# A change to a kernel

A Trainium2 kernel in Tile. Each change is traced through the code before it is run; then its result is given, and at the end why.

## The inputs

The reference program's inputs, by name, type and shape:

~~~text
L0_attn_X: float32 [4, 512, 512]
L0_attn_ln_w: float32 [512]
L0_attn_ln_b: float32 [512]
L0_attn_W_in: float32 [512, 1536]
L0_attn_W_out: float32 [512, 512]
L0_ffn_gate_w: float32 [512, 64]
L0_ffn_bias: float32 [64]
L0_ffn_w_gate: float32 [64, 512, 192]
L0_ffn_w_up: float32 [64, 512, 192]
L0_ffn_w_down: float32 [64, 192, 512]
L0_ffn_ws_gate: float32 [512, 192]
L0_ffn_ws_up: float32 [512, 192]
L0_ffn_ws_down: float32 [192, 512]
~~~

## The kernel

This version passes the check below. Parts that the changes do not touch are left out, as marked.

~~~python
import math
from contextlib import ExitStack
import concourse.bass as bass
import concourse.tile as tile
from concourse import mybir
from concourse.masks import make_identity
from concourse._compat import with_exitstack
F32 = mybir.dt.float32
BF = mybir.dt.bfloat16
U32 = mybir.dt.uint32
I32 = mybir.dt.int32
AF = mybir.ActivationFunctionType
ALU = mybir.AluOpType
AX = mybir.AxisListType
P = 128
B, S, D = 4, 512, 512
T = B * S
NT = T // P
TPB = S // P
DC = D // P
H, DH = 16, 32
HG = P // DH
NC = H // HG
ROT = DH // 2
E, K, F = 64, 6, 192
G, KG = 8, 4
EG = E // G
FH = F // 2
CAP = 96
NEG, BIG = -3.0e38, 3.0e38
EPS = 1e-5
SA, SB = 12, 8
XW = D + E
WS, WX = 2, 3
FT = F // 3
GA = 6
LN2 = math.log(2.0)
W_SCALE = 0.25 * 2.5
class Pieces:
    def __init__(self):
        self.left, self.deferred, self.later = [], [], []
    def add(self, pieces):
        self.left.extend(pieces)
    def take(self):
        if self.left:
            self.left.pop(0)[1]()
    def short(self):
        if self.left and self.left[0][0] < 1.0:
            self.take()
    def long(self, keep=0):
        if sum(p[0] >= 1.0 for p in self.left) > keep:
            self.short()
            self.take()
    def flush(self, n=0):
        todo, self.deferred = self.deferred + self.later[:n], []
        del self.later[:n]
        for go in todo:
            go()
    def all(self):
        while self.left:
            self.take()
            self.flush()
        self.flush(len(self.later))
@with_exitstack
def macaron_kernel(ctx: ExitStack, tc: tile.TileContext, X, ln_w, ln_b, W_in, W_out, gate_w, bias,
                   w_gate, w_up, w_down, ws_gate, ws_up, ws_down, rope, out):
    nc = tc.nc
    X = X.flatten_outer_dims()
    out = out.flatten_outer_dims()
    const = ctx.enter_context(tc.tile_pool(name="const", bufs=1))
    small = ctx.enter_context(tc.tile_pool(name="small", bufs=4))
    xp = ctx.enter_context(tc.tile_pool(name="xp", bufs=1))
    late = ctx.enter_context(tc.tile_pool(name="late", bufs=1))
    wp = ctx.enter_context(tc.tile_pool(name="wp", bufs=WS))
    shelf = xp.tile([P, 9, D], F32, tag="shelf", name="shelf")
    def row_tile(t):
        return shelf[:, t, :] if t < 9 else xp.tile([P, D], F32, tag=f"x{t}", name=f"x{t}")
    dram = ctx.enter_context(tc.tile_pool(name="dram", bufs=1, space=bass.MemoryType.DRAM))
    gw = const.tile([P, DC, E], F32, name="gw")
    nc.scalar.dma_start(gw, gate_w.rearrange("(p c) e -> p c e", c=DC))
    bias_h = const.tile([P, E], F32, name="bias_h")
    nc.scalar.dma_start(bias_h, bias.partition_broadcast(P))
    nc.gpsimd.tensor_scalar(bias_h, bias_h, 0.5, None, ALU.add)
    wsgu = const.tile([P, 2, DC, F], F32, name="wsgu")
    wsd = const.tile([FH, 2, D], F32, name="wsd")
    lnw_b = const.tile([P, D], F32, name="lnw_b")
    lnb_b = const.tile([P, D], F32, name="lnb_b")
    rope_sb = const.tile([P, TPB, 2 * ROT], F32, name="rope_sb")
    ident = const.tile([P, P], F32, name="ident")
    make_identity(nc, ident)
    ones = const.tile([P, P], BF, name="ones")
    nc.gpsimd.memset(ones, 1.0)
    before = const.tile([P, P], BF, name="before")
    nc.gpsimd.affine_select(out=before, in_=ones, compare_op=ALU.is_gt, fill=0.0, base=0,
                            pattern=[[1, P]], channel_multiplier=-1)
    ones8 = const.tile([P, G, G], F32, name="ones8")
    nc.gpsimd.memset(ones8, 1.0)
    lower = const.tile([P, G, G], F32, name="lower")
    nc.gpsimd.affine_select(out=lower, in_=ones8, compare_op=ALU.is_gt, fill=0.0, base=0,
                            pattern=[[1, G], [-1, G]], channel_multiplier=0)
    digit_a = const.tile([P, SA, EG], BF, name="digit_a")
    nc.gpsimd.iota(digit_a, pattern=[[1, SA], [0, EG]], base=1, channel_multiplier=0,
                   allow_small_or_imprecise_dtypes=True)
    digit_b = const.tile([P, SB, EG], BF, name="digit_b")
    nc.gpsimd.iota(digit_b, pattern=[[1, SB], [0, EG]], base=0, channel_multiplier=0,
                   allow_small_or_imprecise_dtypes=True)
    part_1 = const.tile([P, 1], F32, name="part_1")
    nc.gpsimd.iota(part_1, pattern=[[0, 1]], base=1, channel_multiplier=1, allow_small_or_imprecise_dtypes=True)
    part_2 = const.tile([P, 1], F32, name="part_2")
    nc.gpsimd.iota(part_2, pattern=[[0, 1]], base=1 + P, channel_multiplier=1, allow_small_or_imprecise_dtypes=True)
    dump = const.tile([P, 1], F32, name="dump")
    nc.gpsimd.iota(dump, pattern=[[0, 1]], base=T + 1, channel_multiplier=1, allow_small_or_imprecise_dtypes=True)
    same = const.tile([CAP, EG], BF, name="same")
    sel = const.tile([CAP, SB, SA, SB], BF, name="sel")
    pick = const.tile([P, NC, P], F32, name="pick")
    with tc.tile_pool(name="once", bufs=1) as once:
        pick1 = once.tile([P, NC, P], F32, name="pick1")
# ... lines 118 to 123 left out
        eyes = once.tile([CAP, EG, SA], BF, name="eyes")
# ... lines 125 to 128 left out
        band = once.tile([CAP, SA], BF, name="band")
# ... lines 130 to 133 left out
    zero = const.tile([P, XW], F32, name="zero")
    nc.gpsimd.memset(zero, 0.0)
    def row_stats(rows, mv=None):
        mv = small.tile([P, len(rows), 2], F32, tag=f"mv{len(rows)}", name="mv") if mv is None else mv
        for i, r in enumerate(rows):
            st = small.tile([P, 6], F32, tag="st", name="st")
            nc.vector.bn_stats(st, r)
            nc.vector.bn_aggr(mv[:, i, :], st)
        return mv
    def rsqrt(v, n):
        c, rs = (small.tile([P, n], F32, tag=f"{t}{n}", name=t) for t in ("c", "rs"))
        half = small.tile([P, n], I32, tag=f"half{n}", name="half")
        nc.vector.tensor_single_scalar(half, v.bitcast(I32), 1, ALU.arith_shift_right)
        nc.vector.tensor_scalar(rs.bitcast(I32), half, -1.0, float(0x5f3759df), ALU.mult, ALU.add)
        for k in range(3):
            nc.vector.scalar_tensor_tensor(c, rs, -0.5, rs, ALU.mult, ALU.mult)
            nc.vector.tensor_mul(c, c, v)
            nc.vector.scalar_tensor_tensor(rs, c, 1.5, rs, ALU.add, ALU.mult)
            if k == 0:
                yield
        return rs
    def norm_stats(mv, n):
        v = small.tile([P, n], F32, tag=f"v{n}", name="v")
        nc.vector.tensor_scalar(v, mv[:, :, 1], EPS, None, ALU.add)
        return (yield from rsqrt(v, n))
    def both_stats(mv, n):
        v = small.tile([P, 2, n], F32, tag=f"vv{n}", name="vv")
        nc.vector.tensor_scalar(v[:, 0], mv[:, :, 1], EPS, None, ALU.add)
        nc.vector.tensor_scalar(v[:, 1], mv[:, :, 1], 1.0 + EPS, EPS * EPS, ALU.mult, ALU.add)
        return (yield from rsqrt(v.rearrange("p w n -> p (w n)"), 2 * n))
    def transposed(dst, src, n, w, rows, pool, copy):
        ps = pool.tile([P, 512], F32, tag="ps", name="ps_t")
        view = ps[:w, :n * rows].rearrange("p (c r) -> p c r", c=n)
        for c in range(n):
            nc.tensor.transpose(view[:, c, :], src[:, c * w:(c + 1) * w], ident[:rows, :rows])
        return copy(dst, view)
    def gate_up(bT, weights, rows, psum, pool, bufs):
        gu = psum.tile([P, 512], F32, tag="ps", name="gu")
        for c in range(DC):
            nc.tensor.matmul(gu[:rows, :2 * F].rearrange("p (w f) -> p w f", w=2),
                             lhsT=bT[:, c, :], rhs=weights[:, :, c, :], start=c == 0, stop=c == DC - 1)
        sg, h = pool(bufs)
        nc.scalar.activation(sg[:rows], gu[:rows, 0:F], AF.Tanh, scale=0.5)
        def products():
            nc.vector.scalar_tensor_tensor(sg[:rows], sg[:rows], 1.0, gu[:rows, 0:F], ALU.add, ALU.mult)
            nc.vector.tensor_mul(h[:rows], sg[:rows], gu[:rows, F:2 * F])
            return h
        return products
    xn_d = [dram.tile([T + P, XW], F32, tag=f"xn_d{i}", name=f"xn_d{i}") for i in range(2)]
    total = [[dram.tile([T + P, D], F32, tag=f"total{i}{j}", name=f"total{i}{j}") if (i, j) != (1, 0) else out
              for j in range(2)] for i in range(2)]
    def clear(layer, tiles):
        done = [nc.sync.dma_start(total[layer][1][t * P:(t + 1) * P, :], zero[:, :D]).ins for t in tiles]
        if NT in tiles:
            done.append(nc.sync.dma_start(xn_d[layer][T:T + P, :], zero).ins)
            if layer == 0:
                done.append(nc.sync.dma_start(total[layer][0][T:T + P, :], zero[:, :D]).ins)
                done += [nc.sync.dma_start(total[layer][0][t * P:(t + 1) * P, :], zero[:, :D]).ins
                         for t in range(NT - TPB, NT)]
        return done
    SENT = mybir.DependencyInfo(mybir.DependencyClass.Sync, mybir.DependencyReason.DATA)
    loaded = {}
    def load_pair(layer, n, extra):
        at = (n + (0 if layer else WS)) % (WS + WX + layer)
        if at == WS + WX:
            both = xp.tile([P, 9, D], F32, tag="shelf", name="w").rearrange("p k d -> p (k d)")
            gu, dn = both[:, :4 * DC * F], both[:, 4 * DC * F:]
        else:
            pool = extra if at >= WS else wp
            gu = pool.tile([P, 4 * DC * F], F32, tag="wgu", name="w")
            dn = pool.tile([P, 3 * D], F32, tag="wd", name="w")
        wg, wu = gu.rearrange("p (w t c f) -> w p t c f", w=2, t=2, c=DC)
        wd = dn.rearrange("p (k d) -> p k d", k=3)
        two = slice(2 * n, 2 * n + 2)
        loaded[layer, n] = (wg, wu, wd)
        return [lambda: nc.sync.dma_start(wg, w_gate[two].rearrange("t (p c) f -> p t c f", c=DC)),
                lambda: nc.sync.dma_start(wu, w_up[two].rearrange("t (p c) f -> p t c f", c=DC)),
                lambda: nc.sync.dma_start(wd, w_down[two].rearrange("t f d -> (t f) d").rearrange("(p k) d -> p k d", k=3))]
    def load_now(*args):
        for go in load_pair(*args):
            go()
    class Route:
        def __init__(self, layer):
            self.layer = layer
            self.before_g = const.tile([P, E], BF, tag=f"before{layer}", name="before_g")
            nc.vector.memset(self.before_g, 0.0)
            self.acc = const.tile([CAP, G, 2 * SB, EG], BF, tag="acc", name="acc")
            self.en = const.tile([CAP, E], U32, tag="en", name="en")
            self.stats, self.xn, self.xT, self.lgs, self.h, self.hT = {}, {}, {}, {}, {}, {}
            self.M, self.Ms, self.AV, self.late = {}, {}, {}, []
        def use(self, rp, psT, psM, xn_bufs, dig_bufs=1, last=False):
            self.rp, self.psT, self.psM, self.last = rp, psT, psM, last
            self.xn_bufs, self.dig_bufs, self.xp = xn_bufs, dig_bufs, (late, TPB)
        def begin(self, g, xs, tiles=range(TPB)):
            for _ in self.ready(g, row_stats([xs[i] for i in tiles]), tiles):
                pass
        def ready(self, g, mv, tiles=range(TPB)):
            n = len(tiles)
            rs = yield from norm_stats(mv, n)
            off = small.tile([P, n], F32, tag=f"off{n}", name="off")
            self.begun = nc.vector.scalar_tensor_tensor(off, mv[:, :, 0], -1.0, rs, ALU.mult, ALU.mult).ins
            for k, i in enumerate(tiles):
                self.stats[g, i] = rs[:, k:k + 1], off[:, k:k + 1]
        def row(self, g, xs, i):
            t = g * TPB + i
            xn = self.rp.tile([P, D], F32, tag="xn", name="xn", bufs=self.xn_bufs)
            rs, off = self.stats.pop((g, i))
            nc.scalar.activation(xn.rearrange("p (c q) -> p q c", c=DC), xs[i].rearrange("p (q c) -> p q c", c=DC),
                                 AF.Identity, scale=rs, bias=off)
            nc.sync.dma_start(xn_d[self.layer][t * P:(t + 1) * P, 0:D], xn)
            self.xn[g, i] = xn
        def turn(self, g, i):
            xT = self.xp[0].tile([P, DC, P], F32, tag="xT", name="xT", bufs=self.xp[1])
            transposed(xT, self.xn.pop((g, i)), DC, P, P, self.psT, nc.scalar.copy)
            self.xT[g, i] = xT
        def score(self, g, i):
            lg = self.psM.tile([P, 512], F32, tag="ps", name="lg")
            for c in range(DC):
                nc.tensor.matmul(lg[:, :E], lhsT=self.xT[g, i][:, c, :], rhs=gw[:, c, :],
                                 start=c == 0, stop=c == DC - 1)
            if g not in self.lgs:
                self.lgs[g] = self.rp.tile([P, TPB, E], F32, tag="lgs", name="lgs")
            nc.scalar.activation(self.lgs[g][:, i, :], lg[:, :E], AF.Tanh, scale=0.5)
        def choose(self, g):
            for _ in self.choices(g):
                pass
        def choices(self, g):
            rp, tanhs = self.rp, self.lgs[g]
            sb = rp.tile([P, TPB, E], F32, tag="sb", name="sb", bufs=1)
# ... lines 263 to 265 left out
            m1 = rp.tile([P, TPB * G, 4], F32, tag="m1", name="m1", bufs=1)
            m2 = rp.tile([P, TPB * G, 4], F32, tag="m2", name="m2", bufs=1)
            mt = rp.tile([P, TPB * G, 2], F32, tag="mt", name="mt", bufs=1)
# ... lines 269 to 276 left out
            grp = rp.tile([P, TPB, G], F32, tag="grp", name="grp")
# ... lines 278 to 280 left out
            gt = rp.tile([P, TPB, G, G], F32, tag="gt", name="gt", bufs=1)
            eq = rp.tile([P, TPB, G, G], F32, tag="eq", name="eq", bufs=1)
# ... lines 283 to 290 left out
            rank = rp.tile([P, TPB, G], F32, tag="rank", name="rank")
            nc.vector.tensor_reduce(rank, gt, AX.X, ALU.add)
            inn = rp.tile([P, TPB * G], F32, tag="inn", name="inn")
            off = rp.tile([P, TPB * G], F32, tag="off", name="off")
# ... lines 295 to 299 left out
            sx = rp.tile([P, TPB, E + 8 - K], F32, tag="gt", name="sx", bufs=1)
# ... lines 301 to 306 left out
            top = rp.tile([P, TPB, 8], F32, tag="top", name="top")
# ... lines 308 to 310 left out
            sy = rp.tile([P, TPB, E + 8 - K], F32, tag="eq", name="sy", bufs=1)
# ... lines 312 to 314 left out
            M = rp.tile([P, TPB, E], BF, tag="M", name="M", bufs=2 - self.layer)
            nc.vector.tensor_tensor(M, sx[:, :, :E], sy[:, :, :E], ALU.not_equal)
            Ms = rp.tile([P, TPB, E], BF, tag="Ms", name="Ms", bufs=2 - self.layer)
# ... lines 318 to 324 left out
            wt = rp.tile([P, TPB, E], F32, tag="sb", name="wt", bufs=1)
            nc.vector.scalar_tensor_tensor(wt, tanhs, 1.0, M, ALU.add, ALU.mult)
            den = rp.tile([P, TPB], F32, tag="den", name="den")
# ... lines 328 to 332 left out
        def count(self, g):
            rp, M, Ms = self.rp, self.M.pop(g), self.Ms.pop(g)
            pp = self.psM.tile([P, 512], F32, tag="ps", name="pp")
# ... lines 336 to 339 left out
            q = rp.tile([P, TPB, E], I32, tag="eq", name="q", bufs=1)
            nc.vector.tensor_copy(q, ppv)
            nc.vector.tensor_single_scalar(q, q, SB.bit_length() - 1, ALU.arith_shift_right)
            lo = rp.tile([P, TPB, E], BF, tag="lo", name="lo", bufs=1)
            nc.vector.scalar_tensor_tensor(lo, q, -float(SB), ppv, ALU.mult, ALU.add)
            nc.vector.scalar_tensor_tensor(M, ppv, float(CAP), M, ALU.is_lt, ALU.mult)
            hv = rp.tile([P, TPB, E], BF, tag="hv", name="hv", bufs=1)
            nc.vector.scalar_tensor_tensor(hv, q, 1.0, M, ALU.add, ALU.mult)
            self.hv, self.lo = hv, lo
        def digits(self, g, i):
            rp, n = self.rp, 2
            hi, lo = [t[:, i:i + n, :].rearrange("p t (g e) -> p (t g) e", g=G) for t in (self.hv, self.lo)]
            V = rp.tile([P, n * G, 2, SB * EG], BF, tag="V", name="V", bufs=self.dig_bufs)
            nc.vector.tensor_tensor(V[:, :, 1, :].rearrange("p t (b e) -> p t b e", b=SB),
                                    lo.unsqueeze(2).to_broadcast([P, n * G, SB, EG]),
                                    digit_b.unsqueeze(1).to_broadcast([P, n * G, SB, EG]), ALU.is_equal)
            A = rp.tile([P, n * G, SA, EG], BF, tag="A", name="A", bufs=self.dig_bufs)
            nc.vector.tensor_tensor(A, hi.unsqueeze(2).to_broadcast([P, n * G, SA, EG]),
                                    digit_a.unsqueeze(1).to_broadcast([P, n * G, SA, EG]), ALU.is_equal)
            self.AV[g, i] = A, V
        def tokens(self, g, i):
            V = self.AV[g, i][1]
            for j, part in enumerate((part_1, part_2)):
                r = slice(j * G, (j + 1) * G)
                nc.scalar.activation(V[:, r, 0, :], V[:, r, 1, :], AF.Copy, scale=part)
        def spread(self, g, i, psum=None):
            (A, V), n, h = self.AV.pop((g, i)), 2, G // 2
            for k in range(2):
                o = (psum or self.psM).tile([P, 512], F32, tag="ps", name="o")
                ov = o[:CAP].rearrange("p (g w e) -> p g w e", g=h, e=EG)
                for q in range(h):
                    for j in range(n):
                        r = j * G + k * h + q
                        nc.tensor.matmul(ov[:, q].rearrange("p w e -> p (w e)"),
                                         lhsT=A[:, r].rearrange("p a e -> p (a e)"),
                                         rhs=V[:, r].rearrange("p w b -> p (w b)"), start=j == 0, stop=j == n - 1)
                to, pair = self.acc[:, k * h:(k + 1) * h], (g * TPB + i) // n
                index_o, which_o = ov[:, :, :SB], ov[:, :, SB:]
                index, which = to[:, :, :SB], to[:, :, SB:]
                if pair == 0:
                    nc.vector.tensor_copy(index, index_o)
                    nc.vector.memset(which, 0.0)
                else:
                    nc.vector.tensor_tensor(index, index_o, index, ALU.add)
                    nc.vector.scalar_tensor_tensor(which, which_o, float(pair), which, ALU.mult, ALU.add)
        def finish(self, psum=None):
            Z = self.rp.tile([CAP, 2, SB, G, EG], BF, tag="Z", name="Z", bufs=1)
            nc.vector.tensor_tensor(Z.rearrange("p v b g e -> p (v b) g e"), self.acc.rearrange("p g w e -> p w g e"),
                                    same.unsqueeze(1).unsqueeze(1).to_broadcast([CAP, 2 * SB, G, EG]), ALU.mult)
            ps = (psum or self.psM).tile([P, 512], F32, tag="ps", name="slots")
            for b in range(SB):
                nc.tensor.matmul(ps[:CAP, :2 * E].rearrange("p (v e) -> p v e", v=2),
                                 lhsT=sel[:, b].rearrange("p a b -> p (a b)"),
                                 rhs=Z[:, :, b].rearrange("p v g e -> p v (g e)"), start=b == 0, stop=b == SB - 1)
            pt = self.rp.tile([CAP, 2, E], F32, tag="pt", name="pt", bufs=1)
            nc.vector.tensor_copy(pt, ps[:CAP, :2 * E].rearrange("p (v e) -> p v e", v=2))
            none = self.rp.tile([CAP, E], F32, tag="none", name="none", bufs=1)
            nc.vector.tensor_scalar(none, pt[:, 0], 0.0, dump[:CAP], ALU.is_equal, ALU.mult)
            nc.vector.scalar_tensor_tensor(pt[:, 0], pt[:, 1], float(2 * P), pt[:, 0], ALU.mult, ALU.add)
            nc.vector.scalar_tensor_tensor(self.en, pt[:, 0], -1.0, none, ALU.add, ALU.add)
        def gate(self, g, i, bufs=None):
            self.h[g, i] = gate_up(self.xT.pop((g, i)), wsgu, P, self.psM, self.hidden, bufs)
            if bufs is None:
                self.product(g, i)
        def hidden(self, bufs):
            if self.last:
                both = late.tile([P, DC, P], F32, tag="xT", name="sg", bufs=TPB).rearrange("p c q -> p (c q)")
                return both[:, :F], both[:, F:2 * F]
            both = late.tile([P, 2, F], F32, tag="sg", name="sg")
            return both[:, 0, :], both[:, 1, :]
        def product(self, g, i):
            self.h[g, i] = self.h[g, i]()
        def turn_h(self, g, i):
            if self.last:
                hT = late.tile([P, DC, P], F32, tag="xT", name="hT", bufs=TPB)[:FH, 0:2, :]
            else:
                hT = late.tile([FH, 2, P], F32, tag="hT", name="hT")
            transposed(hT, self.h.pop((g, i)), 2, FH, P, self.psT, nc.scalar.copy)
            self.hT[g, i] = hT
        def down(self, g, xs, i, store=True):
            t = g * TPB + i
            so = self.psM.tile([P, 512], F32, tag="ps", name="so")
            hT = self.hT.pop((g, i))
            for c in range(2):
                nc.tensor.matmul(so, lhsT=hT[:, c, :], rhs=wsd[:, c, :], start=c == 0, stop=c == 1)
            nc.vector.scalar_tensor_tensor(xs[i], so, 0.25, xs[i], ALU.mult, ALU.add)
            if store:
                self.late.append((total[self.layer][0][t * P:(t + 1) * P, :], xs[i]))
        def store(self):
            for to, tile_ in self.late:
                nc.sync.dma_start(to, tile_)
            self.late = []
    def experts(layer, en, extra, psA, psB, psD, also):
        with ExitStack() as s:
            ep = s.enter_context(tc.tile_pool(name=f"ep{layer}", bufs=2))
            rows = {}
            def load_rows(e):
                xr = ep.tile([CAP, XW], F32, tag="xr", name="xr", bufs=GA + 5)
                nc.gpsimd.indirect_dma_start(
                    out=xr, out_offset=None, in_=xn_d[layer],
                    in_offset=bass.IndirectOffsetOnAxis(ap=en[:, e:e + 1], axis=0))
                rows[e] = xr
            bTs, hTs = {}, {}
            def turn(e):
                bTs[e] = ep.tile([P, DC, CAP], F32, tag="bT", name="bT", bufs=4)
                transposed(bTs[e], rows[e], DC, P, CAP, psA, nc.vector.tensor_copy)
            def hidden(n):
                wg, wu, _ = loaded[layer, n]
                xa, xb = bTs.pop(2 * n), bTs.pop(2 * n + 1)
                both = []
                for w in (wg, wu):
                    ps = psB.tile([P, 512], F32, tag="ps", name="gu")
                    both.append(ps[:, :3 * CAP])
                    g = both[-1].rearrange("p (k r) -> p k r", k=3)
                    for k in range(3):
                        for c in range(DC):
                            for t, x in enumerate((xa, xb)):
                                nc.tensor.matmul(g[t * FT:(t + 1) * FT, k, :], lhsT=w[:, t, c, k::3], rhs=x[:, c, :],
                                                 start=c == 0, stop=c == DC - 1)
                sg = ep.tile([P, 3 * CAP], F32, tag="sg", name="sg")
                hT = ep.tile([P, 3, CAP], F32, tag="hT", name="hT")
                nc.scalar.activation(sg, both[0], AF.Tanh, scale=0.5)
                nc.vector.scalar_tensor_tensor(sg, sg, 1.0, both[0], ALU.add, ALU.mult)
                nc.vector.tensor_mul(hT.rearrange("p k r -> p (k r)"), sg, both[1])
                hTs[n] = hT
            def down(n):
                wd, hT = loaded.pop((layer, n))[2], hTs.pop(n)
                eos = [psD.tile([P, 512], F32, tag="ps", name="eo") for _ in range(2)]
                for c in range(3):
                    for k in range(2):
                        r = slice(k * FT, (k + 1) * FT)
                        nc.tensor.matmul(eos[k][:CAP], lhsT=hT[r, c, :], rhs=wd[r, c, :], start=c == 0, stop=c == 2)
                for k in range(2):
                    e = 2 * n + k
                    ob = ep.tile([CAP, D], F32, tag="ob", name="ob", bufs=4)
                    nc.scalar.activation(ob, eos[k][:CAP], AF.Copy, scale=rows.pop(e)[:, D + e:D + e + 1])
                    nc.gpsimd.indirect_dma_start(
                        out=total[layer][k], in_=ob, in_offset=None,
                        out_offset=bass.IndirectOffsetOnAxis(ap=en[:, e:e + 1], axis=0),
                        compute_op=ALU.add, **(dict(bounds_check=T - 1, oob_is_err=False) if layer and not k else {}))
            for e in range(GA):
                load_rows(e)
            turn(0)
            turn(1)
            for n in range(E // 2 + 1):
# ... lines 485 to 489 left out
                if n < E // 2:
                    hidden(n)
                    if n + WS + WX + layer < E // 2:
                        *gates, below = load_pair(layer, n + WS + WX + layer, extra)
                        for go in gates:
                            go()
                if n > 0:
                    down(n - 1)
                    for go in lasts:
                        go()
                lasts = [below] if n + WS + WX + layer < E // 2 else []
                also(n)
    ctx.enter_context(tc.manual_schedule(engines={mybir.EngineType.PE}))
    xas = {}
    def load(b, i, op=None):
        rows = slice((b * TPB + i) * P, (b * TPB + i + 1) * P)
        if b < B - 1:
            x = row_tile(b * TPB + i)
            nc.sync.dma_start(x, total[0][0][rows, :])
            xas.setdefault(b, []).append(x)
        x = xas[b][i]
        if b == 0:
            odd = op.tile([P, 2, S], F32, tag="pT", name="odd")[:, 0, :]
            nc.sync.dma_start(odd, total[0][1][rows, :])
            return odd
        for k in range(1 if b < B - 1 else 0, 2):
            nc.gpsimd.dma_start(x, total[0][k][rows, :], accum_op=ALU.add, max_dma_last_dim=D)
    win, chunks = [], []
    def load_win(k):
        if k == 0:
            for _ in range(WS):
                for tag, n in (("wgu", 6), ("wd", 3)):
                    slot = wp.tile([P, n * D], F32, tag=tag, name="w").rearrange("p (c f) -> p c f", c=n)
                    chunks.extend((slot, c) for c in range(n))
        src = (W_out if k == 3 else W_in[:, k * D:(k + 1) * D]).rearrange("(c p) f -> p c f", p=P)
        mine = chunks[k * DC:(k + 1) * DC]
        win.append([slot[:, c, :] for slot, c in mine])
        c = 0
        while c < DC:
            n = sum(other is mine[c][0] for other, _ in mine[c:])
            slot, at = mine[c]
            nc.sync.dma_start(slot[:, at:at + n, :], src[:, c:c + n, :])
            c += n
    with ExitStack() as s:
        extra = s.enter_context(tc.tile_pool(name="wx0", bufs=WX))
        psA = s.enter_context(tc.tile_pool(name="psA", bufs=2, space=bass.MemoryType.PSUM))
        psB = s.enter_context(tc.tile_pool(name="psB", bufs=2, space=bass.MemoryType.PSUM))
        psD = s.enter_context(tc.tile_pool(name="psD", bufs=4, space=bass.MemoryType.PSUM))
        with ExitStack() as f:
            rp = f.enter_context(tc.tile_pool(name="rp0", bufs=2))
            f.enter_context(tc.manual_schedule(engines={mybir.EngineType.SP}))
            xs = []
            for t in range(NT):
# ... lines 543 to 545 left out
                if i == 0:
                    xs.append([])
                xs[g].append(x)
                if t == TPB - 1:
                    nc.sync.dma_start(wsgu[:, 0], ws_gate.rearrange("(p c) f -> p c f", c=DC))
# ... lines 551 to 553 left out
            route.use(rp, psA, psD, 2)
            route.xp = rp, 2 * TPB
            route.begin(0, xs[0])
            for t in range(2 * TPB + 1):
# ... lines 558 to 571 left out
            rest = [go for n in range(WS + WX) for go in load_pair(0, n, extra)]
# ... lines 573 to 576 left out
            def some(n):
                for todo in (rest, more):
                    for _ in range(min(n, len(todo))):
                        todo.pop(0)()
            def spread(g, i):
                route.tokens(g, i)
                route.spread(g, i)
                if i == 0:
                    route.digits(g, 2)
            def count(g):
                route.count(g)
                route.digits(g, 0)
# ... lines 589 to 592 left out
            for g in range(B - 1):
                ahead = g + 2 if g + 2 < B else None
                if ahead:
                    route.row(ahead, xs[ahead], 0)
                if g + 2 == B - 1:
                    route.xp = late, TPB
                for i in range(TPB + 1):
                    if i > 0:
                        route.turn_h(g, i - 1)
                    if i < TPB:
                        route.gate(g, i)
# ... lines 604 to 609 left out
                    if step:
                        step()
                    route.store()
                    some(1)
                    if i > 0:
                        route.down(g, xs[g], i - 1)
            route.finish()
            route.store()
            some(len(more))
        def also(n):
            for k in range(2 * n - E + 6, 2 * n - E + 8):
                if 0 <= k < 3:
                    load_win(k)
        experts(0, route.en, extra, psA, psB, psD, also)
    with ExitStack() as s:
        qp = s.enter_context(tc.tile_pool(name="qp", bufs=2))
        op = s.enter_context(tc.tile_pool(name="op", bufs=4))
        vp = s.enter_context(tc.tile_pool(name="vp", bufs=2))
        ap = s.enter_context(tc.tile_pool(name="ap", bufs=2))
        rp = s.enter_context(tc.tile_pool(name="rp1", bufs=1))
        psS = s.enter_context(tc.tile_pool(name="psS", bufs=3, space=bass.MemoryType.PSUM))
        psT = s.enter_context(tc.tile_pool(name="psT", bufs=2, space=bass.MemoryType.PSUM))
        s.enter_context(tc.manual_schedule(engines={mybir.EngineType.Activation, mybir.EngineType.DVE}))
        route = Route(1)
        route.use(rp, psT, psT, 2)
        class Banks:
            def tile(self, shape, dtype, tag, name):
                return psS.tile([P, 2, S], F32, tag="sc", name=name)[:, 0, :]
        nmq = qp.tile([P, TPB, P], F32, name="nmq", bufs=1)
        nmv = nmq.rearrange("p q (j r) -> p q j r", j=HG)
        xas[B - 1] = xs[B - 1]
        xs, stats, qT, kT, v, nmT, keyed = xas, {}, {}, {}, {}, {}, {}
        work = Pieces()
        def places(b):
            qT[b] = qp.tile([P, DC, S], F32, tag="qT", name="qT")
            kT[b] = qp.tile([P, DC, S], F32, tag="kT", name="kT")
            v[b] = vp.tile([P, TPB, D], F32, tag="v", name="v")
        def first(b, mv, tiles=range(TPB)):
            n = len(tiles)
            rs = yield from both_stats(mv, n)
            off, up = (small.tile([P, n], F32, tag=f"{t}{n}", name=t) for t in ("foff", "up"))
            nc.vector.scalar_tensor_tensor(off, mv[:, :, 0], -1.0, rs[:, 0:n], ALU.mult, ALU.mult)
            nc.vector.tensor_scalar(up, rs[:, 0:n], 1.0, None, ALU.add)
            for k, i in enumerate(tiles):
                stats[b, i] = mv[:, k, 0:1], rs[:, n + k:n + k + 1], off[:, k:k + 1], up[:, k:k + 1]
        def stat_later(b, mv, i):
            work.later.append(lambda: row_stats([xs[b][i]], mv[:, i:i + 1, :]))
        def steps_later(steps):
            work.later.extend([lambda: next(steps, None)] * 2)
        def summed(b):
            mv = small.tile([P, TPB, 2], F32, tag="mv4", name="mv")
            for i in range(TPB):
                stat_later(b, mv, i)
            steps_later(first(b, mv))
        def qkv(b):
            lns, lTs, qks = {}, {}, {}
            def row(i):
# ... lines 667 to 680 left out
                lns[i] = ap.tile([P, D], F32, tag="row", name="ln", bufs=1)
                nc.vector.scalar_tensor_tensor(lns[i], xs[b][i], m, lnw_b, ALU.subtract, ALU.mult)
                nc.vector.scalar_tensor_tensor(lns[i], lns[i], rr, lnb_b, ALU.mult, ALU.add)
            def turn(i):
                lTs[i] = ap.tile([P, DC, P], F32, tag="lT", name="lT")
                transposed(lTs[i], lns.pop(i), DC, P, P, psT, nc.scalar.copy)
            def proj(i, n):
                if n == 0 and i + 1 < TPB:
                    row(i + 1)
                pq = psT.tile([P, 512], F32, tag="ps", name="pq")
# ... lines 691 to 696 left out
                qk = ap.tile([P, H, DH], F32, tag="qk", name="qk")
                rt = ap.tile([P, H, ROT], F32, tag="rt", name="rt")
# ... lines 699 to 701 left out
            def turned(i, qk, rt):
                cosb = rope_sb[:, i, 0:ROT].unsqueeze(1).to_broadcast([P, H, ROT])
                sinb = rope_sb[:, i, ROT:2 * ROT]
                for o in range(2):
                    nc.vector.tensor_tensor(
                        rt[:, :, o:ROT:2], qk[:, :, 1 - o:ROT:2],
                        sinb[:, o:ROT:2].unsqueeze(1).to_broadcast([P, H, ROT // 2]), ALU.mult)
                nc.vector.tensor_tensor(qk[:, :, 0:ROT], qk[:, :, 0:ROT], cosb, ALU.mult)
                nc.vector.tensor_add(qk[:, :, 0:ROT], qk[:, :, 0:ROT], rt)
            def heads(i, n):
                to = (qT, kT)[n][b][:, :, i * P:(i + 1) * P]
                if n == 0:
                    transposed(to, qks.pop((i, n)), DC, P, P, psT, lambda d, f: nc.scalar.activation(
                        d, f, AF.Copy, scale=1.0 / math.sqrt(DH)))
                else:
                    keyed[b] = transposed(to, qks.pop((i, n)), DC, P, P, psT, nc.scalar.copy).ins
                    _, _, off, up = stats[b, i]
                    nc.scalar.activation(xs[b][i], xs[b][i], AF.Identity, scale=up, bias=off)
            pieces = [(0.1, lambda: row(0)), (0.5, lambda: turn(0))]
            for i in range(TPB):
# ... lines 722 to 726 left out
                pieces.append((0.5, lambda i=i: heads(i, 0)))
                pieces.append((0.5, lambda i=i: heads(i, 1)))
            return pieces
        def project(b):
            mv = small.tile([P, TPB, 2], F32, tag="mv4", name="mv")
            def part(q):
                po = psT.tile([P, 512], F32, tag="ps", name="po")
                for c in range(NC):
                    nc.tensor.matmul(po, lhsT=qT[b][:, c, q * P:(q + 1) * P], rhs=win[3][c],
                                     start=c == 0, stop=c == NC - 1)
                nc.vector.tensor_add(xs[b][q], xs[b][q], po)
                if b < B - 1:
                    stat_later(b, mv, q)
                    if q == TPB - 1:
                        steps_later(route.ready(b, mv))
            return [(3.4, lambda q=q: part(q)) for q in range(TPB)]
        def early_rows(b):
            def part(i):
                while (b, i) not in route.stats:
                    work.flush(1)
                route.row(b, xs[b], i)
            return [(0.1, lambda i=i: part(i)) for i in range(2)]
        rest = (1.0, lambda: None)
        def scored(b, chosen):
            def part(i):
                route.score(b, i)
                if i + 2 < TPB:
                    route.row(b, xs[b], i + 2)
                if i == TPB - 1:
                    steps = route.choices(b)
                    chosen.append(lambda: next(steps, None))
                    work.later[:0] = chosen * 7
            pieces = [(0.5, lambda: route.turn(b, 0)), rest]
            for i in range(TPB):
                if i + 1 < TPB:
                    pieces.append((0.5, lambda i=i: route.turn(b, i + 1)))
                pieces.append((1.4, lambda i=i: part(i)))
            return pieces
        def gated(b):
            def part(i):
                route.store()
                if i > 0:
                    route.down(b, xs[b], i - 1)
                route.gate(b, i)
            pieces = []
            for i in range(TPB):
                if i > 0:
                    pieces.append((0.3, lambda i=i: route.turn_h(b, i - 1)))
                pieces.append((4.3, lambda i=i: part(i)))
            return pieces
        def queued(b, chosen):
            def last():
                route.down(b, xs[b], TPB - 1)
                while work.later and work.later[0] in chosen:
                    work.flush(1)
                route.store()
                route.count(b)
            def digits(i):
                if i > 0:
                    route.spread(b, i - 2)
                route.digits(b, i)
            pieces = [(0.3, lambda: route.turn_h(b, TPB - 1)), (1.7, last)]
            for i in (0, 2):
                pieces += [(0.6, lambda i=i: digits(i)), (1.0, lambda i=i: route.tokens(b, i)), rest]
            pieces.append((0.6, lambda: route.spread(b, 2)))
            return pieces
        def sums(b, pieces, keep):
            sm = vp.tile([P, TPB, HG, NC], F32, tag="sm", name="sm", bufs=1)
            def logs(r):
                n = r.stop - r.start
                y, t = (vp.tile([P, TPB, HG, NC], F32, tag=f"log{k}", name=f"log{k}", bufs=1)[:, :, :, 0:n] for k in "yt")
                x, out = sm[:, :, :, r], nmv[:, :, :, r]
                nc.vector.tensor_scalar(y, x.bitcast(I32), LN2 / 2 ** 23, (0.043 - 127.0) * LN2, ALU.mult, ALU.add)
                nc.scalar.activation(t, y, AF.Exp, scale=-1.0)
                yield
                nc.vector.tensor_tensor(t, t, x, ALU.mult)
                nc.vector.scalar_tensor_tensor(y, t, -1.0, y, ALU.add, ALU.add)
                nc.vector.tensor_tensor(out, out, y, ALU.subtract)
                nc.scalar.activation(t, y, AF.Exp, scale=-1.0)
                yield
                nc.vector.tensor_tensor(t, t, x, ALU.mult)
                nc.vector.scalar_tensor_tensor(out, out, 1.0, t, ALU.add, ALU.subtract)
            first = logs(slice(0, NC - 1))
            for c in range(NC):
                for q in range(TPB):
                    if c == NC - 1 and q > 0:
                        next(first, None)
                    if (c, q) == (NC - 1, TPB - 1):
                        rows_of_sums(b, qp, "nmT")
                    scs = [psS.tile([P, 2, S], F32, tag="sc", name="sc") for _ in range(2)]
                    for j in range(HG):
                        rows = slice(j * DH, (j + 1) * DH)
                        nc.tensor.matmul(scs[j // 2][:, j % 2, :], lhsT=qT[b][rows, c, q * P:(q + 1) * P],
                                         rhs=kT[b][rows, c, :], start=True, stop=True)
                    for pair in range(2):
                        nc.vector.tensor_reduce(nmv[:, q, 2 * pair:2 * pair + 2, c], scs[pair], AX.X, ALU.max,
                                                negate=True)
                    pieces.flush(1)
                    pieces.short()
                    for j in range(HG):
                        nc.scalar.activation(scs[j // 2][:, j % 2, :], scs[j // 2][:, j % 2, :], AF.Exp,
                                             bias=nmq[:, q, j * DH + c:j * DH + c + 1],
                                             accum_out=sm[:, q, j, c:c + 1])
                    pieces.long(keep)
            return logs(slice(NC - 1, NC))
        def rows_of_sums(b, pool, tag):
            nmT.setdefault(b, []).append(pool.tile([P, S], F32, tag=tag, name="nmT", bufs=1))
            ps = psT.tile([P, 512], F32, tag="ps", name="ps_m")
            for q in range(TPB):
                nc.tensor.transpose(ps[:, q * P:(q + 1) * P], nmq[:, q, :], ident)
            nc.scalar.copy(nmT[b][-1], ps)
        def context(b, pieces, room, logs):
            cx = {}
            def scores(c, kt):
                scs = [psS.tile([P, 2, S], F32, tag="sc", name="sct") for _ in range(2)]
                for j in range(HG):
                    rows = slice(j * DH, (j + 1) * DH)
                    nc.tensor.matmul(scs[j // 2][:, j % 2, :], lhsT=kT[b][rows, c, kt * P:(kt + 1) * P],
                                     rhs=qT[b][rows, c, :], start=True, stop=False)
                for j in range(HG):
                    rows = slice(j * DH, j * DH + NC)
                    nc.tensor.matmul(scs[j // 2][:, j % 2, :], lhsT=pick[rows, c, :],
                                     rhs=nmT[b][c // (NC - 1)][rows, :], start=False, stop=True)
                return scs
            def exps(scs):
                pTs = [op.tile([P, 2, S], F32, tag="pT", name="pT") for _ in range(2)]
                for pair in range(2):
                    nc.scalar.activation(pTs[pair], scs[pair], AF.Exp)
                return pTs
            def values(c, kt, pTs):
                if kt == 0:
                    if room:
                        cx[c] = psT.tile([P, 512], F32, tag="ps", name="cx")
                    elif c % 2 == 0:
                        both = psS.tile([P, 2, S], F32, tag="sc", name="cx")
                        cx[c], cx[c + 1] = both[:, 0, :], both[:, 1, :]
                for j in range(HG):
                    h = c * HG + j
                    nc.tensor.matmul(cx[c][j * DH:(j + 1) * DH, :], lhsT=v[b][:, kt, h * DH:(h + 1) * DH],
                                     rhs=pTs[j // 2][:, j % 2, :], start=kt == 0, stop=kt == TPB - 1)
                if kt == TPB - 1:
                    nc.vector.tensor_copy(qT[b][:, c, :], cx.pop(c))
            held = None
            for c in range(NC):
                for kt in range(TPB):
                    scs = scores(c, kt)
                    if c == 0 and kt > 0:
                        next(logs, None)
                    if (c, kt) == (1, 0):
                        rows_of_sums(b, ap, "row")
                    pieces.short()
                    pTs = exps(scs)
                    if held is not None:
                        values(*held)
                    pieces.long()
                    pieces.flush(2)
                    held = (c, kt, pTs)
            values(*held)
        pieces, following = qkv(0), qkv(1)
# ... lines 886 to 888 left out
        for i in range(TPB + 1):
# ... lines 890 to 893 left out
            if i > 0:
                route0.turn_h(B - 1, i - 1)
                route0.down(B - 1, xs[B - 1], i - 1, False)
        nc.vector.memset(nmq, 0.0)
        places(0)
        places(1)
        work.add(pieces)
        done = 0
        while work.left:
            work.take()
            done += 1
            if done == len(pieces) // 3:
                summed(1)
            work.flush(1)
        work.add(following)
        for ins in clear(1, range(NT + 1)):
            tc.add_manual_dep(ins, keyed[0].name, SENT, reason="behind the loads of the sums")
        chosen = []
        for b in range(B):
            if b > 0:
                pieces = project(b - 1)
                if b + 1 < B:
                    places(b + 1)
                    following = qkv(b + 1)
                    pieces.insert(3, following.pop(0))
                    work.add(pieces + following[:-5] + early_rows(b - 1) + following[-5:])
                else:
                    work.add(pieces + [rest, rest] + early_rows(b - 1) + scored(b - 1, chosen) + gated(b - 1))
            logs = sums(b, work, 2)
            work.all()
            if b + 2 == B:
                load_now(1, 0, None)
            if b + 1 == B:
                load_now(1, WS + WX, None)
            if b == 0:
                summed(2)
                summed(3)
            elif b < B - 1:
                chosen = []
                work.add(scored(b - 1, chosen) + gated(b - 1) + queued(b - 1, chosen))
            else:
                work.add([rest, rest] + queued(b - 1, chosen))
            context(b, work, b in (0, B - 1), logs)
            work.all()
            chosen = []
        for k, p in enumerate(project(B - 1)):
            p[1]()
            if k > 0:
                route.begin(B - 1, xs[B - 1], (0, 1) if k == 1 else (k,))
        load_now(1, 1, None)
    with ExitStack() as s:
        extra = s.enter_context(tc.tile_pool(name="wx1", bufs=WX))
        for n in range(WS, WS + WX):
            load_now(1, n, extra)
        psA = s.enter_context(tc.tile_pool(name="psA1", bufs=2, space=bass.MemoryType.PSUM))
        psB = s.enter_context(tc.tile_pool(name="psB1", bufs=2, space=bass.MemoryType.PSUM))
        psD = s.enter_context(tc.tile_pool(name="psD1", bufs=4, space=bass.MemoryType.PSUM))
        with ExitStack() as f:
            g = B - 1
            route.use(f.enter_context(tc.tile_pool(name="rp2", bufs=1)), psA, psD, TPB, 2, True)
# ... lines 954 to 968 left out
            route.count(g)
            route.store()
            for i in (0, 2):
                route.digits(g, i)
# ... lines 973 to 977 left out
            for i in range(TPB):
                route.product(g, i)
                route.turn_h(g, i)
                if i > 0:
                    route.down(g, xs[g], i - 1)
            route.down(g, xs[g], TPB - 1)
            route.store()
        experts(1, route.en, extra, psA, psB, psD, lambda n: None)
        for t in range(NT):
            rows = slice(t * P, (t + 1) * P)
            nc.gpsimd.dma_start(out[rows, :], total[1][1][rows, :], accum_op=ALU.add, max_dma_last_dim=D)
_INS = ['L0_attn_X', 'L0_attn_ln_w', 'L0_attn_ln_b', 'L0_attn_W_in', 'L0_attn_W_out', 'L0_ffn_gate_w',
        'L0_ffn_bias', 'L0_ffn_w_gate', 'L0_ffn_w_up', 'L0_ffn_w_down', 'L0_ffn_ws_gate', 'L0_ffn_ws_up',
        'L0_ffn_ws_down']
def _rope_table():
    import numpy as np
    f = np.float32
    inv = f(1.0) / np.power(f(10000.0), np.arange(0, ROT, 2, dtype=f) / f(ROT)).astype(f)
    ang = np.arange(S, dtype=f)[:, None] * inv[None, :]
    cos, sin = np.repeat(np.cos(ang), 2, axis=1), np.repeat(np.sin(ang), 2, axis=1)
    sin[:, 0::2] *= f(-1.0)
    return np.ascontiguousarray(np.concatenate([cos, sin], axis=1).astype(f))
def kernel(**inputs):
    import numpy as _np
# ... lines 1002 to 1009 left out
    for name, a in given.items():
        arrays[f"in_{name}_dram"] = a
        args.append(nc.dram_tensor(f"in_{name}_dram", a.shape, _mybir.dt.from_np(a.dtype), kind="ExternalInput").ap())
    args.append(nc.dram_tensor("out_0_dram", (B, S, D), _mybir.dt.float32, kind="ExternalOutput").ap())
    with _tile.TileContext(nc) as tc:
        macaron_kernel(tc, *args)
    r = _run(nc, [arrays], core_ids=[0])
    return r.results[0]["out_0_dram"]
~~~

## The check

Each version is built for the chip and then run in the instruction-level simulator with its race detector on. The run must end, and the outputs must be finite and agree with the reference within bounds. A version can fail by a data race, a semaphore race, a deadlock, NaN or inf, wrong values, a read of memory that it has not written, or a refusal by the build. The simulator fills memory that was never written with NaN and refuses most reads of bytes that still belong to an earlier tile. Tile gives a tile its slot at its first write; tiles of one tag take their slots in the order in which the code first writes them, while other ready work may be reordered; a deadlock over slots is found when the kernel is built.

## Change 1, to the kernel above

~~~diff
--- before.py
+++ after.py
@@ -194,7 +194,7 @@
     SENT = mybir.DependencyInfo(mybir.DependencyClass.Sync, mybir.DependencyReason.DATA)
     loaded = {}
     def load_pair(layer, n, extra):
-        at = (n + (0 if layer else WS)) % (WS + WX + layer)
+        at = (n + (0 if layer else WS)) % (WS + WX + 1)
         if at == WS + WX:
             both = xp.tile([P, 9, D], F32, tag="shelf", name="w").rearrange("p k d -> p (k d)")
             gu, dn = both[:, :4 * DC * F], both[:, 4 * DC * F:]
@@ -489,15 +489,15 @@
                     turn(2 * n + 3)
                 if n < E // 2:
                     hidden(n)
-                    if n + WS + WX + layer < E // 2:
-                        *gates, below = load_pair(layer, n + WS + WX + layer, extra)
+                    if n + WS + WX + 1 < E // 2:
+                        *gates, below = load_pair(layer, n + WS + WX + 1, extra)
                         for go in gates:
                             go()
                 if n > 0:
                     down(n - 1)
                     for go in lasts:
                         go()
-                lasts = [below] if n + WS + WX + layer < E // 2 else []
+                lasts = [below] if n + WS + WX + 1 < E // 2 else []
                 also(n)
     ctx.enter_context(tc.manual_schedule(engines={mybir.EngineType.PE}))
     xas = {}
@@ -569,7 +569,7 @@
                         with tc.issue_after(route.begun):
                             route.begin(later, xs[later])
                     route.choose(0)
-            rest = [go for n in range(WS + WX) for go in load_pair(0, n, extra)]
+            rest = [go for n in (0, 1, 2, 4, 5) for go in load_pair(0, n, extra)]
             more = [lambda t=t: clear(0, (t,)) for t in range(NT + 1)]
             more += [lambda: nc.sync.dma_start(rope_sb, rope.rearrange("(i p) c -> p i c", p=P)),
                      lambda: nc.sync.dma_start(lnw_b, ln_w.partition_broadcast(P)),
@@ -616,6 +616,7 @@
             route.finish()
             route.store()
             some(len(more))
+            load_now(0, 3, extra)
         def also(n):
             for k in range(2 * n - E + 6, 2 * n - E + 8):
                 if 0 <= k < 3:
@@ -762,21 +763,23 @@
                     pieces.append((0.5, lambda i=i: route.turn(b, i + 1)))
                 pieces.append((1.4, lambda i=i: part(i)))
             return pieces
-        def gated(b):
+        def gated(b, tiles=range(TPB)):
             def part(i):
                 route.store()
                 if i > 0:
                     route.down(b, xs[b], i - 1)
                 route.gate(b, i)
+            def last():
+                route.down(b, xs[b], TPB - 1)
+                route.store()
             pieces = []
-            for i in range(TPB):
+            for i in tiles:
                 if i > 0:
                     pieces.append((0.3, lambda i=i: route.turn_h(b, i - 1)))
                 pieces.append((4.3, lambda i=i: part(i)))
-            return pieces
+            return pieces + ([(0.3, lambda: route.turn_h(b, TPB - 1)), (1.7, last)] if TPB - 1 in tiles else [])
         def queued(b, chosen):
             def last():
-                route.down(b, xs[b], TPB - 1)
                 while work.later and work.later[0] in chosen:
                     work.flush(1)
                 route.store()
@@ -785,7 +788,7 @@
                 if i > 0:
                     route.spread(b, i - 2)
                 route.digits(b, i)
-            pieces = [(0.3, lambda: route.turn_h(b, TPB - 1)), (1.7, last)]
+            pieces = [(1.0, last)]
             for i in (0, 2):
                 pieces += [(0.6, lambda i=i: digits(i)), (1.0, lambda i=i: route.tokens(b, i)), rest]
             pieces.append((0.6, lambda: route.spread(b, 2)))
@@ -918,7 +921,7 @@
                     pieces.insert(3, following.pop(0))
                     work.add(pieces + following[:-5] + early_rows(b - 1) + following[-5:])
                 else:
-                    work.add(pieces + [rest, rest] + early_rows(b - 1) + scored(b - 1, chosen) + gated(b - 1))
+                    work.add(pieces + gated(b - 2, (2, 3)) + early_rows(b - 1) + scored(b - 1, chosen) + gated(b - 1))
             logs = sums(b, work, 2)
             work.all()
             if b + 2 == B:
@@ -930,7 +933,7 @@
                 summed(3)
             elif b < B - 1:
                 chosen = []
-                work.add(scored(b - 1, chosen) + gated(b - 1) + queued(b - 1, chosen))
+                work.add(scored(b - 1, chosen) + gated(b - 1, range(TPB if b == 1 else 2)) + queued(b - 1, chosen))
             else:
                 work.add([rest, rest] + queued(b - 1, chosen))
             context(b, work, b in (0, B - 1), logs)
@@ -977,10 +980,11 @@
             route.finish(psB)
             for i in range(TPB):
                 route.product(g, i)
-                route.turn_h(g, i)
+            for i in range(TPB + 1):
+                if i < TPB:
+                    route.turn_h(g, i)
                 if i > 0:
                     route.down(g, xs[g], i - 1)
-            route.down(g, xs[g], TPB - 1)
             route.store()
         experts(1, route.en, extra, psA, psB, psD, lambda n: None)
         for t in range(NT):
~~~

### Trace

1. The hunks, in order.
- H1: `load_pair` takes the modulus `WS + WX + 1` = 6 for both layers. It touches tags `wgu`, `wd` and `shelf`.
- H2: `experts` prefetches `n + 6` in layer 0 too, where it was `n + 5`.
- H3: `rest` holds layer 0 pairs 0, 1, 2, 4, 5, where it was 0..4.
- H4: adds `load_now(0, 3, extra)` after the first phase's `some(len(more))`.
- H5: `gated` takes `tiles` and appends the last `turn_h` and `down` when tile 3 is in it.
- H6: `queued` loses that `turn_h` and that `down`.
- H7 and H8: `gated(1)` is split, tiles 0, 1 in `context(2)` and tiles 2, 3 in `sums(3)`.
- H9: the last layer 1 group's `turn_h`/`down` loop is reshaped.

2. H1 slots for layer 0, `at = (n + 2) % 6`: n=0→2, 1→3, 2→4, 3→5, 4→0, 5→1, 6→2, ..., 9→5, ..., 31→3. Positions 2, 3, 4 take `extra` (bufs WX = 3), and 0, 1 take `wp` (bufs WS = 2). Position 5 meets `if at == WS + WX` and takes `xp.tile([P, 9, D], F32, tag="shelf", name="w")`. Before the change layer 0 used modulus 5 and never reached 5. Size: 9·512 = 4608 floats; gates 4·4·192 = 3072 and down 3·512 = 1536, total 4608. The shape fits exactly.

3. H2 and H3 coverage. Preloaded are 0, 1, 2, 4, 5 and 3 by `load_now`. The loop at n=0 loads 6, at n=1 loads 7, at n=25 loads 31; at n=26, 32 < 32 is false. Every pair 0..31 is loaded once. Pair 6 reuses position 2, which pair 0 held. Its gates are issued after `hidden(0)`, and its `below` waits in `lasts` until `down(0)` at n=1. Pair 9 reuses the shelf at n=3, after `hidden(3)`, likewise. Between layer 0 weights alone the rotation closes.

4. Who else owns tag `shelf`? At the top, `shelf = xp.tile([P, 9, D], F32, tag="shelf", name="shelf")`, in `xp` with bufs=1. `row_tile(t)` returns `shelf[:, t, :]` for t < 9, always a view of that first tile. The first phase's row-loading lines are partly left out (543 to 545), but the later use is printed. `load(b, i)` runs `x = row_tile(b * TPB + i)` and `nc.sync.dma_start(x, total[0][0][rows, :])` for b < 3. For b=0, i=0..3 that is shelf rows 0..3; for b=1, rows 4..7; for b=2, i=0, row 8. It then appends x to `xas`, which becomes `xs` for attention, and `xs[b][i]` is read and written up to `route.down`.

5. Does the first shelf tile end before pair 3's tile begins? In layer 1 the passing code calls `load_now(1, WS + WX, None)` in b=3 after `work.all()`, where groups 0 to 2 have finished: the shelf tile has had its last access. In layer 0 the new call stands before `experts(0, ...)`, while `load` runs after it, in the attention section, on the same handle `shelf`. No hunk makes a new shelf tile for `row_tile`. For t ≥ 9 `row_tile` calls `xp.tile` afresh, so those rows would be safe; rows 0..8 are not.

6. Following the dependence. Tag `shelf` has one slot. Pair 3's tile gets it at its first write, `nc.sync.dma_start(wg, ...)`, which needs the release of the first shelf tile. That release depends on every accessor of the tile, including `load(0, 0)`'s write of `shelf[:, 0, :]` and the later uses of `xs[0][0]`. `load(0, 0)` reads `total[0][0]` rows 0..127. Layer 0's `experts` writes `total[layer][k]` by indirect DMA for all experts, so that read comes after every scatter into `total[0][0]`.

7. Which scatter needs pair 3? `down(3)` pops `loaded[0, 3]` and, with k=0, scatters expert 6 into `total[0][0]`. It needs `hTs[3]`, made by `hidden(3)` from pair 3's `wg` and `wu`. The circle: pair 3's load → release of shelf → `load(0, 0)` → scatter of expert 6 → `hidden(3)` and `down(3)` → pair 3's load. Every link is a data or slot dependence, so no reordering of ready work opens it. Pairs 9, 15, 21, 27 would queue behind the same slot.

8. Could left-out lines rebind `shelf`? Lines 667 to 680 and 886 to 893 surround the calls of `load`. `row_tile` reads the name in the enclosing kernel function, and the printed rows of `load` use it unchanged. The passing version needs no rebinding, since the first tile lives on until b=3, and the diff adds none. The circle stands on printed lines.

9. H5 to H8. b=1: `gated(0, range(4))` gives `down(0, 0..3)`, then `queued(0)`. b=2 context: `gated(1, range(2))` gives gate(1,0), turn_h(1,0), down(1,0), gate(1,1). b=3 sums: turn_h(1,1), then `part(2)` does down(1,1) and gate(1,2); turn_h(1,2), down(1,2), gate(1,3); turn_h(1,3), down(1,3), store. Each `hT` and `h` key is made before its pop.

10. Slots of `xT` in `late`, bufs 4: `scored(1)` fills four; gates (1,2) and (1,3) free theirs in b=3, written before `scored(2)`'s `turn(2, 0)`. The order does not cross. `queued(1)` runs `count(1)` before down(1,1); it pops M and Ms only, in its printed part, so it does not need the shared expert's result. All downs of group 1 come in `sums(3)`'s work, ended by `work.all()` before the layer 1 shelf load.

11. H9: `turn_h(g, 0)`, `turn_h(g, 1)`, `down(0)`, ..., `turn_h(3)`, `down(2)`, `down(3)`. With `last`, `hT` and `sg` share tag `xT` with 4 slots, as before. Products 0..3 come first, and each `turn_h` is the last reader of its `h`. The four h tiles are already placed when `turn_h(g, 0)` asks for a fifth slot. Its slot needs the release of h(0), but that release needs the transposes and then the copy in `transposed`: the transposes read h(0) into PSUM, after which the copy's `hT` can take the slot. This closes.

12. Weighing. The piece split and the last loop hold. The shelf slot holds a circular wait on every schedule, found when the kernel is built and before any value is computed. The forecast is a deadlock over the `shelf` slot.

Verdict before the run: it deadlocks (chance of passing: 4 in 100).

### Result

The version deadlocked.

~~~text
DeadlockException: Deadlock detected!
Tile w_1377 (needed by I-1378, InstDMACopy from kernel.py::209) is waiting for a slot of tag 'shelf' of pool 'xp' (bufs=1); all of that tag's slots are held by shelf_70.
Tile w_1881 (needed by I-1883, InstDMACopy from kernel.py::209) is waiting for a slot of tag 'wgu' of pool 'wp' (bufs=2); all of that tag's slots are held by w_509, w_511.
Tile w_1882 (needed by I-2003, InstDMACopy from kernel.py::211) is waiting for a slot of tag 'wd' of pool 'wp' (bufs=2); all of that tag's slots are held by w_510, w_512.
Tile w_2081 (needed by I-2083, InstDMACopy from kernel.py::209) is waiting for a slot of tag 'wgu' of pool 'wx0' (bufs=3); all of that tag's slots are held by w_1501, w_1582, w_1682.
Tile w_1683 (needed by I-1803, InstDMACopy from kernel.py::211) is waiting for a slot of tag 'wd' of pool 'wx0' (bufs=3); all of that tag's slots are held by w_1502, w_1583, w_508.
Tile xr_1808 (needed by I-1811, InstDMACopy from kernel.py::438) is waiting for a slot of tag 'xr' (without tag= or offset=, a tile's tag is its name) of pool 'ep0' (bufs=11); all of that tag's slots are held by xr_1402, xr_1406, xr_1424, xr_1428, xr_1505, xr_1509, xr_1605, xr_1609, xr_1705, xr_1709, xr_1804.
If the tiles on a line above must be live at the same time, raise bufs= for their tag or give some of them another tag.
  line 1018, in kernel: with _tile.TileContext(nc) as tc:
~~~

## Trying a fix

Steps 4 to 7 found it: w_1377 is pair 3's tile, shelf_70 is the first shelf, and the wgu, wd and xr lines queue behind it. The repair must end shelf_70 at the first phase, so load needs a fresh shelf tile after experts(0, ...).

~~~diff
--- before.py
+++ after.py
@@ -623,4 +623,5 @@
                     load_win(k)
         experts(0, route.en, extra, psA, psB, psD, also)
+        shelf = xp.tile([P, 9, D], F32, tag="shelf", name="shelf")
     with ExitStack() as s:
         qp = s.enter_context(tc.tile_pool(name="qp", bufs=2))
~~~

row_tile reads the name when called, so load now writes a new tile. The slot passes from the first rows to pairs 3, 9, 15, 21, 27, then to the attention rows, then to layer 1's weights, each in written order. No extra space is taken. The left-out lines could keep an old view of the shelf, and the split of gated, never reached by a run, could hide a second fault; both look unlikely. Chance of passing: 84 in 100.

The patched version passed the check.

The pass confirms that a second shelf tile, first written by `load` after the layer 0 experts, breaks the circle; the patched version was not run on a chip. The patch cures the fault and keeps the sixth position. The slot puts that load behind pair 27's last use, where its read of `total[0][0]` (step 6) already puts it. It gives up no printed part of the change. The split of `gated` and the reshaped loop ran only together with it.

## Why change 1 failed

The rule that decides the case is that a slot is freed only after all accessors of its tile, however late in the code they stand; that is how Tile releases a tile. A tag with one slot therefore cannot lend it out between two uses of one handle. In the kernel before the change layer 0 used modulus 5 and never reached position 5, and layer 1 took the shelf only in b=3, after rows 0 to 8 were done.

On a chip. The build stops while the instructions are being ordered, so no program exists and nothing reaches a chip.

The trace in hindsight. The forecast before the run was right, and steps 4 to 7 decided it. The run of the failing version settles that the first shelf tile holds the slot, and the run of the patched version that a new tile for the attention rows opens the circle. Step 4's "read and written up to `route.down`" is false if taken as the tile's last use, for it omits the queued store: `self.late.append(...)` sends `xs[i]` out in `store` after `down`. Step 5 is false in "groups 0 to 2 have finished": in the passing code `down(2, 3)` stands in `queued(2)`, whose pieces run in `context(3)`, after the shelf load; that row is 11, not on the shelf, so the shelf tile has still had its last access. Step 10 is false in "All downs of group 1 come in `sums(3)`'s work": `down(1, 0)` runs in `context(2)`, as step 9 says. Step 11 is false in "that release needs the transposes and then the copy": the reads of h(0) are the transposes alone; the copy reads PSUM and writes `hT`. Step 8 is false in "The circle stands on printed lines": the body of `load` is printed, but its calls are in left-out lines. That they stand in the attention section follows from its argument `op`, a pool made there, and from the message that shelf_70 still holds the slot.

To carry over. When a change puts a new tile into a tag whose slots may all be held, check whether the tile that holds the slot it needs is still accessed later in the code, and whether that later access depends on work that needs the new tile.
